# A change to a kernel

A Trainium2 kernel in raw Bass. Each change is traced through the code before it is run; then its result is given, and at the end why.

## The inputs

From the reference program:

~~~python
kernel_name = 'mk_conv_preact_d2_conv_nchw256_r2_2fc7af'
~~~

The reference program's inputs, by name, type and shape:

~~~text
x: float32 [4, 128, 48, 48]
L0_conv_w_offset: float32 [27, 128, 3, 3]
L0_conv_b_offset: float32 [27]
L0_conv_w_conv: float32 [128, 128, 3, 3]
L0_conv_b_conv: float32 [128]
L0_conv_gamma: float32 [128]
L0_conv_beta: float32 [128]
L1_conv_weight: float32 [128, 128, 3, 3]
L1_conv_bias: float32 [128]
~~~

## The kernel

This version passes the check below.

~~~python
import concourse.bass as bass
from concourse import mybir
from contextlib import ExitStack
F32 = mybir.dt.float32
I32 = mybir.dt.int32
ALU = mybir.AluOpType
ACT = mybir.ActivationFunctionType
P = 128
B, H, W = 4, 48, 48
HW = H * W
TAPS = 9
PW = W + 2
TILES = 3
CP = TILES * P
ROWS = CP // W
CHUNKS = HW // CP
ALL = B * CHUNKS
GROUP = 4
EPS = 1e-5
SIDE = H + 1
TABLE = SIDE * SIDE
ROUND = 12582912.0
NEWTON = 3
RSTEPS = 4 + 2 * NEWTON
LERPS = 3 * TILES
STEPS = 15
SHORT_STEPS = 12
BY_TILE = (0, ALL - 1)
TAP_SETS = ((0, 1, 2), (3, 4, 5), (6, 7, 8))
LAST_SETS = ((0, 1, 2), (3, 4, 5), (6, 7), (8,))
TILE_ROWS = 3
LERP = 3
LEAD = 4
PAUSE_EVERY, PAUSE_UNIT = 3, 1
SUMS, TURNS = 5, 3
IMAGES = 2
def copy_lag(c):
    return 1 if c in BY_TILE else 3
def conv_lag(c):
    return 1 if c in BY_TILE else 2
def conv_place(n, part):
    if n == 1:
        return 0, part
    return (n - 1, 0) if part == 2 else (n - 2, len(items(n - 2)) - 2 + part)
def turn_place(n):
    return (0, 3) if n == 1 else (n - 1, 1)
def index_place(n):
    return (0, 4) if n == 1 else (n - 1, 2)
def items(c):
    if c not in BY_TILE:
        return [[(k, t) for t in range(TILES)] for k in range(TAPS)]
    return [[(k, t) for k in taps] for t in range(TILES) for taps in (LAST_SETS if (c, t) == (ALL - 1, TILES - 1) else TAP_SETS)]
def first_item(c):
    return sum(len(items(i)) for i in range(c))
def pauses_to(c, i):
    n = first_item(c) + i + 1
    return n // PAUSE_EVERY if n % PAUSE_EVERY == 0 and n < first_item(ALL) - 1 else 0
def units_before(c, i):
    return c * TAPS * TILES + sum(len(units) for units in items(c)[:i])
def all_items():
    return [(c, i) for c in range(ALL) for i in range(len(items(c)))]
def last_use(c, unit):
    return next(i for i, units in enumerate(items(c)) if unit in units)
def part_count(c):
    return c + 2
def pos_step(part):
    return (SHORT_STEPS + (part - 1) * STEPS if part else 0) + 2
def landed(c, i):
    return 16 * sum(len(items(e)[i]) - (1 if pauses_to(e, i) else 0) for e in range(c + 1) if i < len(items(e)))
BANDS = 4
BR = H // BANDS
BP = BR * W
HB = BP // 2
HALF = W // 2
INV_EXTRA = (1, 3)
XN_PARTS = 3
X0 = (0, 1, 2, 4, CHUNKS)
BAND_ORDER = (1, 0, 3, 2)
MIX = 4
def build(nc, x_d, tab_d, woff_d, wconv_d, w1_d, boff_d, par_d, grid_d, out_d):
    with ExitStack() as ctx:
        def sb(name, shape, dt=F32):
            return ctx.enter_context(nc.sbuf_tensor(name, shape, dt))
        def ps(name):
            return ctx.enter_context(nc.psum_tensor(name, [P, 512], F32))
        def sem(name):
            return ctx.enter_context(nc.semaphore(name))
        x = sb("x", [P, B * HW])
        o = sb("o", [P, B * HW])
        xn = sb("xn", [P, IMAGES * PW, PW])
        g = sb("g", [P, TAPS, TILES, 4, P])
        mixed = g[:].rearrange("p k t q c -> p (k t q c)")[:, 0:MIX * PW * HALF].rearrange("p (m r w) -> p m r w", m=MIX, w=HALF)
        acc = sb("acc", [P, SUMS, TILES, P])
        cols = sb("cols", [P, TURNS, CP])
        woff = sb("woff", [P, TAPS, 27])
        wconv = sb("wconv", [P, TAPS, P])
        wcs = sb("wcs", [P, 2, TAPS, P])
        w1 = sb("w1", [P, TAPS, P])
        w1_rows = w1[:].rearrange("p (y x) c -> p y x c", x=3)
        w_mix = sb("w_mix", [P, 9, P])
        w_plus, w_minus, w_outer = (w_mix[:, i:i + 3, :] for i in (0, 3, 6))
        boff = sb("boff", [27, 1])
        params = sb("params", [P, 4])
        grid = sb("grid", [P, CHUNKS, TILES, 18])
        ident = sb("ident", [P, P])
        gavg = sb("gavg", [P, P])
        om = sb("om", [27, CP])
        mask = sb("mask", [P, TILES, 9])
        pos = sb("pos", [P, TILES, 18])
        low = sb("low", [P, TILES, 18])
        less_frac = sb("less_frac", [P, TILES, 18])
        rest = sb("rest", [P, TILES, 18])
        edge = sb("edge", [P, TILES, 18])
        inside = sb("inside", [P, TILES, 18])
        vm = sb("vm", [P, TILES, 9])
        vsum = sb("vsum", [P, TILES, 9])
        vt = sb("vt", [9, CP])
        ut = sb("ut", [9, 2, P])
        my = sb("my", [P, 2, TILES, 9])
        row = sb("row", [P, TILES, 9])
        idx = sb("idx", [P, 2, TILES, 9], I32)
        wt = sb("wt", [P, 2, 4, TILES, 9])
        bst = sb("bst", [P, 2 * BANDS, 6])
        mv = sb("mv", [P, 2])
        dev = sb("dev", [P, 2])
        gscale = sb("gscale", [P, 2 * B])
        gshift = sb("gshift", [P, 2 * B, 17])
        ost = sb("ost", [P, ALL, 6])
        last_stats = sb("last_stats", [P, 15])
        omv = sb("omv", [P, 2])
        wz = sb("wz", [P, TILES, 9])
        rq = sb("rq", [P, 4])
        eps = sb("eps", [P, 1])
        std = sb("std", [P, 2 * B + 1])
        bna = sb("bna", [P, 4])
        OMT = ps("OMT")
        VU = ps("VU")
        TP = (ps("TP0"), ps("TP1"))
        CO = (ps("CO0"), ps("CO1"))
        PA = (ps("PA0"), ps("PA1"))
        OM, OT, ST = OMT[0:27, 0:CP], OMT[:, CP:CP + 96], OMT[:, 500:502]
        VT, UT = VU[0:9, 0:CP], VU[0:9, CP:CP + P]
        MX = ((OMT, VU, *TP), (*CO, *PA))
        x0_in = [sem(f"x0{i}_in") for i in range(4)]
        xr_in = [sem(f"x{b}_in") for b in range(1, B)]
        wo_in = sem("wo_in")
        gr_in = sem("gr_in")
        wc_in = sem("wc_in")
        w1_in = sem("w1_in")
        consts = sem("consts")
        stats_in = sem("stats_in")
        dev_ready = sem("dev_ready")
        group_sums = sem("group_sums")
        gn_ready = sem("gn_ready")
        group_terms = sem("group_terms")
        xn_ready = sem("xn_ready")
        wcs_ready = sem("wcs_ready")
        u_summed = sem("u_summed")
        u_copied = sem("u_copied")
        om_ready = sem("om_ready")
        om_copied = sem("om_copied")
        om_turned = sem("om_turned")
        mask_ready = sem("mask_ready")
        idx_ready = sem("idx_ready")
        wt_ready = sem("wt_ready")
        v_ready = sem("v_ready")
        v_turned = sem("v_turned")
        v_copied = sem("v_copied")
        paused = sem("paused")
        gathered = [sem(f"gathered{i}") for i in range(max(len(items(c)) for c in range(ALL)))]
        scaled = sem("scaled")
        lerped = sem("lerped")
        turned = sem("turned")
        copied = sem("copied")
        conved = sem("conved")
        out_copied = sem("out_copied")
        index_step = sem("index_step")
        rsqrt_step = sem("rsqrt_step")
        bn_terms = sem("bn_terms")
        warm = sem("warm")
        std_ready = sem("std_ready")
        inv_ready = sem("inv_ready")
        bn_ready = sem("bn_ready")
        w_mixed = sem("w_mixed")
        relued = sem("relued")
        added = sem("added")
        summed = sem("summed")
        normed = sem("normed")
        mixed0 = sem("mixed0")
        mixed_ready = sem("mixed_ready")
        conv1 = sem("conv1")
        unmixed = sem("unmixed")
        finished = sem("finished")
        stored = sem("stored")
        block = ctx.enter_context(nc.Block())
        def interior(t, row, rows):
            return t[:, row:row + rows, 1:1 + W]
        def scale_of(n):
            return gscale[:, n:n + 1]
        def shift_of(n):
            return gshift[:, n, 8:9]
        def rows_of(t, start, n):
            return t[:, start:start + n].rearrange("p (r w) -> p r w", w=W)
        def co_bank(c, t):
            return CO[(c + t) % 2] if c == ALL - 1 and c in BY_TILE else CO[c % 2]
        def add_band(eng, b, j):
            s = b * HW + j * BP
            return eng.tensor_tensor(x[:, s:s + BP], x[:, s:s + BP], o[:, s:s + BP], ALU.add)
        def mix(eng, b, h, m):
            first, rows = (0, BR + 2) if h == 0 else (h * BR + 2, BR)
            src = xn[:, b % IMAGES * PW + first:b % IMAGES * PW + first + rows, :]
            d0, d2 = src[:, :, 0:W:2], src[:, :, 2:PW:2]
            d1, d3 = src[:, :, 1:W:2], src[:, :, 3:PW:2]
            p, q, op = ((d0, d2, ALU.subtract), (d1, d2, ALU.add), (d2, d1, ALU.subtract), (d1, d3, ALU.subtract))[m]
            return eng.tensor_tensor(mixed[:, m, first:first + rows, :], p, q, op)
        @block.sync
        def _(sp):
            for i in (0, 2):
                sp.dma_start(x[:, X0[i] * CP:X0[i + 1] * CP], x_d[:, 0, X0[i] * CP:X0[i + 1] * CP]).then_inc(x0_in[i], 16)
            sp.dma_start(woff[:], woff_d).then_inc(wo_in, 16)
            sp.dma_start(boff[:], boff_d).then_inc(wo_in, 16)
            sp.dma_start(grid[:], grid_d).then_inc(gr_in, 16)
            sp.dma_start(wconv[:], wconv_d).then_inc(wc_in, 16)
            sp.dma_start(params[:], par_d).then_inc(wc_in, 16)
            for b in range(1, B):
                if b > 1:
                    sp.wait_ge(xr_in[b - 2], 16)
                sp.dma_start(x[:, b * HW:(b + 1) * HW], x_d[:, b]).then_inc(xr_in[b - 1], 16)
            sp.dma_start(w1[:], w1_d).then_inc(w1_in, 16)
            for n in range(B * BANDS):
                sp.wait_ge(finished, 2 * n + 2)
                sp.dma_start(out_d[:, n * BP:(n + 1) * BP], x[:, n * BP:(n + 1) * BP]).then_inc(stored, 16)
            sp.wait_ge(stored, 16 * B * BANDS)
        @block.gpsimd
        def _(pl):
            xn4 = xn[:].rearrange("p (b r) w -> p b r w", b=IMAGES)
            pl.memset(wz[:], 0.0).then_inc(consts, 1)
            pl.memset(eps[:], EPS).then_inc(consts, 1)
            pl.memset(last_stats[:, 0:1], float(B * HW - 2 * P)).then_inc(consts, 1)
            pl.memset(gshift[:], 0.0).then_inc(consts, 1)
            pl.memset(gavg[:], 1.0 / GROUP).then_inc(consts, 1)
            pl.memset(ident[:], 0.0).then_inc(consts, 1)
            gv = gavg[:].rearrange("p (a b) -> p a b", b=GROUP)
            pl.wait_ge(consts, 5)
            pl.affine_select(out=gv, in_=gv, compare_op=ALU.is_ge, fill=0.0, base=0,
                             pattern=[[-GROUP, P // GROUP], [0, GROUP]], channel_multiplier=1).then_inc(consts, 1)
            pl.wait_ge(consts, 7)
            pl.affine_select(out=gv, in_=gv, compare_op=ALU.is_ge, fill=0.0, base=GROUP - 1,
                             pattern=[[GROUP, P // GROUP], [0, GROUP]], channel_multiplier=-1).then_inc(consts, 1)
            pl.affine_select(out=ident[:], in_=ident[:], compare_op=ALU.not_equal, fill=1.0, base=0,
                             pattern=[[-1, P]], channel_multiplier=1).then_inc(consts, 1)
            pl.memset(xn4[:, :, 0:PW:PW - 1, :], 0.0).then_inc(consts, 1)
            pl.memset(xn4[:, :, 1:1 + H, 0:PW:PW - 1], 0.0).then_inc(consts, 1)
            for c in range(ALL):
                pl.wait_ge(idx_ready, 1 if c == 0 else part_count(c))
                for i, units in enumerate(items(c)):
                    if c == 0 and i == len(TAP_SETS):
                        pl.wait_ge(idx_ready, 2)
                    if c:
                        used = max(last_use(c - 1, unit) for unit in units)
                        if i < len(items(c - 1)):
                            used = max(used, i)
                        pl.wait_ge(lerped, units_before(c - 1, used + 1) * LERP)
                    if first_item(c) + i >= LEAD:
                        pl.wait_ge(turned, first_item(c) + i - LEAD + 1)
                    for n, (k, t) in enumerate(units):
                        pl.indirect_dma_start(
                            out=g[:, k, t].rearrange("p q c -> p (q c)"), out_offset=None, in_=tab_d,
                            in_offset=bass.IndirectOffsetOnAxis(ap=idx[:, c % 2, t, k:k + 1], axis=0),
                        ).then_inc(paused if n == PAUSE_UNIT and pauses_to(c, i) else gathered[i], 16)
                    if pauses_to(c, i):
                        pl.wait_ge(paused, 16 * pauses_to(c, i))
            def add(b):
                for j in range(0, BANDS, 2):
                    pl.wait_ge(relued, b * BANDS + (BAND_ORDER.index(j) + 1))
                    add_band(pl, b, j).then_inc(added, 1)
            def mix_band(b, h):
                pl.wait_ge(normed, b * BANDS + (h + 1))
                if b:
                    pl.wait_ge(conv1, MIX * ((b - 1) * BANDS + min(h + 2, BANDS)))
                for m in range(MIX):
                    mix(pl, b, h, m).then_inc(mixed_ready, 1)
            add(0)
            for b in range(B - 1):
                mix_band(b, 1)
                mix_band(b, 2)
                add(b + 1)
                mix_band(b, 3)
                mix_band(b + 1, 0)
            for h in range(1, BANDS):
                mix_band(B - 1, h)
        @block.tensor
        def _(pe):
            def group_mean(n):
                pe.wait_ge(group_terms, 2 * n + 1)
                nc.tensor.matmul(ST[:, 0:1], gavg[:], mv[:, 0:1], start=True, stop=True).then_inc(group_sums, 1)
            def group_var(n):
                pe.wait_ge(group_terms, 2 * n + 2)
                nc.tensor.matmul(ST[:, 1:2], gavg[:], dev[:, 1:2], start=True, stop=True).then_inc(group_sums, 1)
            def shift_sums(b):
                pe.wait_ge(gn_ready, b + 1)
                for k in range(TAPS):
                    last = nc.tensor.matmul(UT, gshift[:, b, 8 - k:17 - k], wconv[:, k, :], start=(k == 0), stop=(k == TAPS - 1))
                last.then_inc(u_summed, 1)
            def warm_up(n):
                for _ in range(n):
                    nc.tensor.matmul(PA[0][:, 0:P], gavg[:], gavg[:], start=True, stop=True)
            def offset_conv(c, taps=range(TAPS), first=0, rows=ROWS):
                row = c // CHUNKS % IMAGES * PW + c % CHUNKS * ROWS + first
                for k in taps:
                    last = nc.tensor.matmul(OM[:, first * W:(first + rows) * W], woff[:, k, :],
                                            xn[:, row + k // 3:row + k // 3 + rows, k % 3:k % 3 + W],
                                            start=(k == 0), stop=(k == TAPS - 1))
                if taps[-1] == TAPS - 1:
                    last.then_inc(om_ready, 1)
            def turn_offsets(part, tiles=range(TILES)):
                pe.wait_ge(om_copied, part + 1)
                for t in tiles:
                    last = nc.tensor.transpose(OT[:, 32 * t:32 * t + 27], om[:, t * P:(t + 1) * P], ident[0:27, 0:27])
                last.then_inc(om_turned, 1)
            def turn_v(c):
                pe.wait_ge(v_ready, c + 1)
                for t in range(TILES):
                    last = nc.tensor.transpose(VT[:, t * P:(t + 1) * P], vsum[:, t, :], ident[:])
                last.then_inc(v_turned, 1)
            def conv_shift(c, t, lo, hi):
                if c == ALL - 1:
                    pe.wait_ge(out_copied, c + t - 1)
                elif c > 1:
                    pe.wait_ge(out_copied, c - 1)
                pe.wait_ge(u_copied, c // CHUNKS + 1)
                pe.wait_ge(v_copied, c + 1)
                nc.tensor.matmul(co_bank(c, t)[:, lo:hi], ut[:, c // CHUNKS % 2, :], vt[:, lo:hi], start=True, stop=False)
            def conv_item(c, i):
                units = items(c)[i]
                s = first_item(c) + i
                runs = [(k, t, P) for k, t in units] if c in BY_TILE else [(units[0][0], 0, CP)]
                if i == 0:
                    pe.wait_ge(wcs_ready, c // CHUNKS + 1)
                for n, (k, t, size) in enumerate(runs):
                    if k == 0:
                        conv_shift(c, t, t * P, t * P + size)
                    if n == 0:
                        pe.wait_ge(copied, s + 1)
                    last = nc.tensor.matmul(co_bank(c, t)[:, t * P:t * P + size], wcs[:, c // CHUNKS % 2, k, :], cols[:, s % TURNS, n * P:n * P + size],
                                            start=False, stop=(k == TAPS - 1))
                last.then_inc(conved, 1)
            def turn_item(c, i):
                units = items(c)[i]
                s = first_item(c) + i
                pe.wait_ge(lerped, units_before(c, i + 1) * LERP)
                if s > 1:
                    pe.wait_ge(copied, s - 1)
                for n in range(len(units)):
                    last = nc.tensor.transpose(TP[s % 2][:, n * P:(n + 1) * P], acc[:, s % SUMS, n, :], ident[:])
                last.then_inc(turned, 1)
            pe.wait_ge(consts, 8)
            warm_up(14)
            group_mean(0)
            warm_up(2)
            group_var(0)
            warm_up(7)
            pe.wait_ge(wo_in, 32)
            pe.wait_ge(xn_ready, 1)
            offset_conv(0, first=0, rows=TILE_ROWS)
            pe.wait_ge(consts, 9)
            turn_offsets(0, (0,))
            pe.wait_ge(mask_ready, 1)
            pe.wait_ge(xn_ready, 2)
            offset_conv(0, first=TILE_ROWS, rows=ROWS - TILE_ROWS)
            turn_offsets(1, (1, 2))
            pe.wait_ge(wc_in, 32)
            shift_sums(0)
            pe.wait_ge(u_copied, 1)
            turn_v(0)
            order = all_items()
            convs = 0
            for c in range(ALL):
                b, j = c // CHUNKS + 1, c % CHUNKS
                ahead = c + 1 < ALL
                prep = b < B
                for k in range(len(items(c))):
                    for n in range(c + 1, min(c + 3, ALL)):
                        for part in range(3):
                            if conv_place(n, part) != (c, k):
                                continue
                            if part == 0:
                                pe.wait_ge(wt_ready, part_count(n - 1))
                                pe.wait_ge(xn_ready, 2 * (n // CHUNKS) + XN_PARTS)
                            offset_conv(n, range(3 * part, 3 * part + 3))
                    turn_item(c, k)
                    while convs <= first_item(c) + k - conv_lag(c):
                        conv_item(*order[convs])
                        convs += 1
                    if ahead and turn_place(c + 1) == (c, k):
                        turn_offsets(part_count(c + 1) - 1)
                    if ahead and k == 6:
                        if prep and j >= 4:
                            pe.wait_ge(u_copied, b + 1)
                        turn_v(c + 1)
                    if prep and (j, k) == (2, 3):
                        pe.wait_ge(wt_ready, part_count(c + 1))
                        group_mean(b)
                    if prep and (j, k) == (2, 6):
                        group_var(b)
                    if prep and (j, k) == (4, 2):
                        pe.wait_ge(v_copied, c + 1)
                        shift_sums(b)
            for item in order[convs:]:
                conv_item(*item)
            warm_up(12)
            pe.wait_ge(relued, 1)
            warm_up(10)
            def layer1_band(n, h, stats=None):
                if n > 1:
                    pe.wait_ge(finished, 2 * (n - 1))
                for m in range(MIX):
                    if n == 0:
                        pe.wait_ge(mixed0, m + 1)
                    else:
                        pe.wait_ge(mixed_ready, MIX * (n - 1) + m + 1)
                    for ky in range(3):
                        w = (w1_rows[:, ky, 0], w_plus[:, ky], w_minus[:, ky], w1_rows[:, ky, 2])[m]
                        r = h * BR + ky
                        last = nc.tensor.matmul(MX[h % 2][m][:, 0:HB], w, mixed[:, m, r:r + BR, :], start=(ky == 0), stop=(ky == 2))
                    last.then_inc(conv1, 1)
                    if stats is not None and m == 0:
                        group_mean(stats)
                    if stats is not None and m == 2:
                        group_var(stats)
            pe.wait_ge(w_mixed, 4)
            group_mean(B)
            group_var(B)
            for b in range(B):
                for h in range(BANDS):
                    layer1_band(b * BANDS + h, h, b + B + 1 if h == 2 and b + 1 < B else None)
        @block.scalar
        def _(act):
            def norm_xn(b, part):
                first, last = (((0, TILE_ROWS + 1), (TILE_ROWS + 1, ROWS + 1), (ROWS + 1, H)) if b == 0 else ((0, ROWS + 1), (ROWS + 1, H)))[part]
                act.wait_ge(gn_ready, b + 1)
                nc.scalar.activation(interior(xn, b % IMAGES * PW + 1 + first, last - first), rows_of(x, b * HW + first * W, (last - first) * W),
                                     ACT.Identity, scale=scale_of(b), bias=shift_of(b)).then_inc(xn_ready, 1)
            def scale_weights(b):
                act.wait_ge(gn_ready, b + 1)
                act.wait_ge(wc_in, 32)
                if b > 1:
                    act.wait_ge(conved, first_item((b - 1) * CHUNKS))
                nc.scalar.activation(wcs[:, b % 2].rearrange("p k c -> p (k c)"), wconv[:].rearrange("p k c -> p (k c)"),
                                     ACT.Copy, scale=scale_of(b)).then_inc(wcs_ready, 1)
            def copy_u(b):
                act.wait_ge(u_summed, b + 1)
                nc.scalar.activation(ut[:, b % 2, :], UT, ACT.Copy).then_inc(u_copied, 1)
            def copy_offsets(part, lo=0, hi=CP):
                act.wait_ge(om_ready, part + 1)
                nc.scalar.activation(om[:, lo:hi], OM[:, lo:hi], ACT.Identity, bias=boff[:]).then_inc(om_copied, 1)
            def masks(part, lo=0, hi=TILES):
                act.wait_ge(om_turned, part + 1)
                act.wait_ge(index_step, pos_step(part))
                nc.scalar.activation(mask[:, lo:hi], OT.rearrange("p (t n) -> p t n", n=32)[:, lo:hi, 18:27], ACT.Sigmoid).then_inc(mask_ready, 1)
            def deviation_of(n):
                act.wait_ge(group_sums, 2 * n + 2)
                nc.scalar.activation(std[:, n:n + 1], ST[:, 1:2], ACT.Sqrt, bias=eps[:]).then_inc(std_ready, 1)
            def copy_v(c):
                act.wait_ge(v_turned, c + 1)
                if c:
                    act.wait_ge(conved, first_item(c - 1) + (1 if c - 1 not in BY_TILE else (TILES - 1) * len(TAP_SETS) + 1))
                nc.scalar.activation(vt[:], VT, ACT.Copy).then_inc(v_copied, 1)
            def copy_cols(c, i):
                size = len(items(c)[i]) * P
                s = first_item(c) + i
                act.wait_ge(turned, s + 1)
                if s >= TURNS:
                    act.wait_ge(conved, s - TURNS + 1)
                nc.scalar.activation(cols[:, s % TURNS, 0:size], TP[s % 2][:, 0:size], ACT.Copy).then_inc(copied, 1)
            def copy_out_tile(t):
                lo, hi = t * P, (t + 1) * P
                act.wait_ge(conved, first_item(ALL) if t == TILES - 1 else first_item(ALL - 1) + (t + 1) * len(TAP_SETS))
                nc.scalar.activation(o[:, (ALL - 1) * CP + lo:(ALL - 1) * CP + hi], co_bank(ALL - 1, t)[:, lo:hi],
                                     ACT.Identity, bias=params[:, 0:1]).then_inc(out_copied, 1)
            def copy_out(c):
                act.wait_ge(conved, first_item(c + 1))
                nc.scalar.activation(o[:, c * CP:(c + 1) * CP], CO[c % 2][:, 0:CP], ACT.Identity, bias=params[:, 0:1]).then_inc(out_copied, 1)
            def scale_item(c, i):
                s = first_item(c) + i
                act.wait_ge(gathered[i], landed(c, i))
                if pauses_to(c, i):
                    act.wait_ge(paused, 16 * pauses_to(c, i))
                if s > 1:
                    act.wait_ge(lerped, (units_before(c, i - 1) if i else units_before(c - 1, len(items(c - 1)) - 1)) * LERP)
                for n, (k, t) in enumerate(items(c)[i]):
                    nc.scalar.activation(PA[s % 2][:, n * P:(n + 1) * P], g[:, k, t, 0, :], ACT.Copy,
                                         scale=wt[:, c % 2, 0, t, k:k + 1]).then_inc(scaled, 1)
            for i in (1, 3):
                act.dma_start(x[:, X0[i] * CP:X0[i + 1] * CP], x_d[:, 0, X0[i] * CP:X0[i + 1] * CP]).then_inc(x0_in[i], 16)
            act.wait_ge(consts, 2)
            nc.scalar.activation(mask[:, 0, 0:1], wz[:, 0, 0:1], ACT.Sqrt, bias=eps[:])
            deviation_of(0)
            act.wait_ge(consts, 11)
            norm_xn(0, 0)
            nc.scalar.activation(mask[:, 2], wz[:, 2], ACT.Sigmoid).then_inc(warm, 1)
            norm_xn(0, 1)
            act.wait_ge(wo_in, 32)
            copy_offsets(0, 0, TILE_ROWS * W)
            masks(0, 0, 1)
            norm_xn(0, 2)
            copy_offsets(1, TILE_ROWS * W, CP)
            masks(1, 1, TILES)
            copy_u(0)
            act.wait_ge(wt_ready, 1)
            scale_item(0, 0)
            scale_weights(0)
            copy_v(0)
            order = all_items()
            copies = 0
            for c in range(ALL):
                b, j = c // CHUNKS + 1, c % CHUNKS
                ahead = c + 1 < ALL
                prep = b < B
                act.wait_ge(wt_ready, part_count(c))
                for k in range(1 if c == 0 else 0, len(items(c))):
                    scale_item(c, k)
                    while copies <= first_item(c) + k - copy_lag(c):
                        copy_cols(*order[copies])
                        copies += 1
                    if c and k == (1 if c in BY_TILE else 5):
                        copy_out(c - 1)
                    if c == ALL - 1 and k == 3:
                        nc.scalar.activation(rq[:, 0:1], eps[:], ACT.Sqrt, bias=eps[:]).then_inc(warm, 1)
                    if c == ALL - 1 and k in (4, 7):
                        copy_out_tile(k // len(TAP_SETS) - 1)
                    if ahead and turn_place(c + 1) == (c, k):
                        copy_offsets(part_count(c + 1) - 1)
                    if ahead and index_place(c + 1) == (c, k):
                        masks(part_count(c + 1) - 1)
                    if ahead and k == 7:
                        copy_v(c + 1)
                    if prep and (j, k) == (3, 7):
                        norm_xn(b, 0)
                    if prep and (j, k) == (4, 0):
                        norm_xn(b, 1)
                    if prep and (j, k) == (4, 2):
                        scale_weights(b)
                    if prep and (j, k) == (4, 5):
                        copy_u(b)
            for item in order[copies:]:
                copy_cols(*item)
            copy_out_tile(TILES - 1)
            def relu(b):
                for j in BAND_ORDER:
                    ob = o[:, b * HW + j * BP:b * HW + (j + 1) * BP]
                    nc.scalar.activation(ob, ob, ACT.Relu, scale=bna[:, 0:1], bias=bna[:, 1:2]).then_inc(relued, 1)
            def normalise(b):
                act.wait_ge(gn_ready, b + B + 1)
                for h in range(BANDS):
                    first, last = (h * BR + 1 if h else 0), min((h + 1) * BR + 1, H)
                    if b >= IMAGES:
                        if b > IMAGES or h:
                            act.wait_ge(mixed_ready, MIX * ((b - IMAGES) * BANDS + h))
                        else:
                            act.wait_ge(mixed0, MIX)
                    nc.scalar.activation(interior(xn, b % IMAGES * PW + first + 1, last - first), rows_of(x, b * HW + first * W, (last - first) * W),
                                         ACT.Identity, scale=scale_of(b + B), bias=shift_of(b + B)).then_inc(normed, 1)
            act.wait_ge(bn_terms, ALL + 6)
            nc.scalar.activation(std[:, 2 * B:], omv[:, 1:2], ACT.Sqrt, bias=eps[:]).then_inc(std_ready, 1)
            act.wait_ge(bn_ready, 2)
            for b in range(B):
                relu(b)
                deviation_of(b + B)
                normalise(b)
        @block.vector
        def _(dve):
            def rsqrt(n, out, var):
                done = [0]
                def step(ins):
                    done[0] += 1
                    ins.then_inc(rsqrt_step, 1)
                    dve.wait_ge(rsqrt_step, n * RSTEPS + done[0])
                v, y, t, nv = (rq[:, i:i + 1] for i in range(4))
                nc.vector.tensor_scalar(nv, var, EPS, -0.5, ALU.add, ALU.mult).then_inc(rsqrt_step, 1)
                done[0] += 1
                step(nc.vector.tensor_scalar(v, var, EPS, None, ALU.add))
                step(nc.vector.tensor_scalar(t.bitcast(I32), v.bitcast(I32), 1, None, ALU.arith_shift_right))
                step(nc.vector.tensor_scalar(y.bitcast(I32), t.bitcast(I32), -1.0, float(0x5F3759DF), ALU.mult, ALU.add))
                for i in range(NEWTON):
                    step(nc.vector.tensor_scalar(t, y, y, nv, ALU.mult, ALU.mult))
                    step(nc.vector.scalar_tensor_tensor(out if i == NEWTON - 1 else y, t, 1.5, y, ALU.add, ALU.mult))
            stats_done = [0]
            def aggregate(slots):
                dve.wait_ge(stats_in, stats_done[0])
                nc.vector.bn_aggr(mv[:], bst[:, 0:slots].rearrange("p a b -> p (a b)")).then_inc(group_terms, 1)
            def deviation(n):
                dve.wait_ge(group_sums, 2 * n + 1)
                dve.wait_ge(group_terms, 2 * n + 1)
                nc.vector.tensor_tensor(dev[:, 0:1], mv[:, 0:1], ST[:, 0:1], ALU.subtract).then_inc(dev_ready, 1)
                dve.wait_ge(dev_ready, n + 1)
                nc.vector.scalar_tensor_tensor(dev[:, 1:2], dev[:, 0:1], dev[:, 0:1], mv[:, 1:2], ALU.mult, ALU.add).then_inc(group_terms, 1)
            stds = [0]
            def inverse_std(n, out):
                stds[0] += 1
                dve.wait_ge(std_ready, stds[0])
                nc.vector.reciprocal(out, std[:, n:n + 1]).then_inc(inv_ready, 1)
                dve.wait_ge(inv_ready, stds[0] + INV_EXTRA[stds[0] > 1])
            def group_scale_std(n):
                inverse_std(n, scale_of(n))
                nc.vector.scalar_tensor_tensor(shift_of(n), ST[:, 0:1], -1.0, scale_of(n), ALU.mult, ALU.mult).then_inc(gn_ready, 1)
            def group_scale(n, nr):
                dve.wait_ge(group_sums, 2 * n + 2)
                rsqrt(nr, scale_of(n), ST[:, 1:2])
                nc.vector.scalar_tensor_tensor(shift_of(n), ST[:, 0:1], -1.0, scale_of(n), ALU.mult, ALU.mult).then_inc(gn_ready, 1)
            def statistics(b):
                for j in range(CHUNKS):
                    if b == 0 and j in X0:
                        dve.wait_ge(x0_in[X0.index(j)], 16)
                    nc.vector.bn_stats(bst[:, j, :], x[:, b * HW + j * CP:b * HW + (j + 1) * CP]).then_inc(stats_in, 1)
                stats_done[0] += CHUNKS
                aggregate(CHUNKS)
            steps = [0]
            def indices(c, part, lo=0, hi=TILES):
                def step(ins):
                    steps[0] += 1
                    ins.then_inc(index_step, 1)
                    dve.wait_ge(index_step, steps[0])
                assert steps[0] + 2 == pos_step(part)
                s = steps[0]
                b, j = divmod(c, CHUNKS)
                ot = OT.rearrange("p (t n) -> p t n", n=32)
                n = slice(lo, hi)
                mv_y, mv_x = less_frac[:, n, 0:9], less_frac[:, n, 9:18]
                dve.wait_ge(om_turned, part + 1)
                nc.vector.scalar_tensor_tensor(low[:, n], ot[:, n, 0:18], -0.5, grid[:, j, n], ALU.add, ALU.add).then_inc(index_step, 1)
                nc.vector.scalar_tensor_tensor(pos[:, n], grid[:, j, n], -ROUND, ot[:, n, 0:18], ALU.add, ALU.add).then_inc(index_step, 1)
                dve.wait_ge(index_step, s + 1)
                nc.vector.tensor_scalar(low[:, n], low[:, n], ROUND - 1.0, ROUND + H - 1.0, ALU.max, ALU.min).then_inc(index_step, 1)
                dve.wait_ge(index_step, s + 2)
                nc.vector.tensor_scalar(pos[:, n], pos[:, n], -1.0, float(H), ALU.max, ALU.min).then_inc(index_step, 1)
                dve.wait_ge(index_step, s + 3)
                nc.vector.tensor_scalar(row[:, n], low[:, n, 0:9], -ROUND, float(SIDE), ALU.add, ALU.mult).then_inc(index_step, 1)
                dve.wait_ge(index_step, s + 5)
                nc.vector.scalar_tensor_tensor(idx[:, c % 2, n], low[:, n, 9:18], float(b * TABLE + SIDE + 1) - ROUND, row[:, n], ALU.add, ALU.add).then_inc(idx_ready, 1)
                nc.vector.scalar_tensor_tensor(less_frac[:, n], low[:, n], -ROUND, pos[:, n], ALU.add, ALU.subtract).then_inc(index_step, 1)
                steps[0] = s + 6
                dve.wait_ge(index_step, s + 6)
                step(nc.vector.tensor_scalar(rest[:, n], less_frac[:, n], 1.0, None, ALU.add))
                dve.wait_ge(mask_ready, part + 1)
                nc.vector.tensor_tensor(my[:, 0, n], mask[:, n], rest[:, n, 0:9], ALU.mult).then_inc(index_step, 1)
                steps[0] += 1
                step(nc.vector.scalar_tensor_tensor(my[:, 1, n], mask[:, n], -1.0, mv_y, ALU.mult, ALU.mult))
                for q in range(4):
                    if q % 2:
                        last = nc.vector.scalar_tensor_tensor(wt[:, c % 2, q, n], my[:, q // 2, n], -1.0, mv_x, ALU.mult, ALU.mult)
                    else:
                        last = nc.vector.tensor_tensor(wt[:, c % 2, q, n], my[:, q // 2, n], rest[:, n, 9:18], ALU.mult)
                    if q < 3:
                        last.then_inc(index_step, 1)
                        steps[0] += 1
                last.then_inc(wt_ready, 1)
                if hi < TILES:
                    return
                step(nc.vector.tensor_scalar(edge[:], pos[:], -1.0, float(H), ALU.mult, ALU.add))
                step(nc.vector.scalar_tensor_tensor(inside[:], pos[:], 1.0, edge[:], ALU.add, ALU.min))
                step(nc.vector.scalar_tensor_tensor(vm[:], inside[:, :, 0:9], 1.0, mask[:], ALU.min, ALU.mult))
                if c:
                    dve.wait_ge(v_turned, c)
                nc.vector.scalar_tensor_tensor(vsum[:], inside[:, :, 9:18], 1.0, vm[:], ALU.min, ALU.mult).then_inc(v_ready, 1)
            def tile_statistics(t):
                dve.wait_ge(out_copied, ALL + t)
                out = last_stats[:, 3 + 6 * (t - 1):9 + 6 * (t - 1)] if t else ost[:, ALL - 1, :]
                lo = (ALL - 1) * CP + t * P
                nc.vector.bn_stats(out, o[:, lo:lo + P]).then_inc(bn_terms, 1)
            def out_statistics(c):
                dve.wait_ge(out_copied, c + 1)
                nc.vector.bn_stats(ost[:, c, :], o[:, c * CP:(c + 1) * CP]).then_inc(bn_terms, 1)
            def lerp_item(c, i):
                units = items(c)[i]
                s = first_item(c) + i
                done = units_before(c, i)
                dve.wait_ge(gathered[i], landed(c, i))
                if pauses_to(c, i):
                    dve.wait_ge(paused, 16 * pauses_to(c, i))
                dve.wait_ge(scaled, done + len(units))
                for q in range(1, 4):
                    for n, (k, t) in enumerate(units):
                        if q > 1:
                            dve.wait_ge(lerped, done * LERP + (q - 2) * len(units) + n + 1)
                        if q == 3 and n == 0 and s >= SUMS:
                            dve.wait_ge(turned, s - SUMS + 1)
                        a = PA[s % 2][:, n * P:(n + 1) * P]
                        nc.vector.scalar_tensor_tensor(acc[:, s % SUMS, n, :] if q == 3 else a, g[:, k, t, q, :],
                                                       wt[:, c % 2, q, t, k:k + 1], a, ALU.mult, ALU.add).then_inc(lerped, 1)
            statistics(0)
            deviation(0)
            y, t, nv = (rq[:, i:i + 1] for i in range(1, 4))
            dve.wait_ge(group_sums, 2)
            dve.wait_ge(std_ready, 1)
            nc.vector.tensor_scalar(nv, ST[:, 1:2], EPS, -0.5, ALU.add, ALU.mult).then_inc(inv_ready, 1)
            inverse_std(0, y)
            nc.vector.tensor_scalar(t, y, y, nv, ALU.mult, ALU.mult).then_inc(inv_ready, 1)
            dve.wait_ge(inv_ready, 3)
            nc.vector.scalar_tensor_tensor(scale_of(0), t, 1.5, y, ALU.add, ALU.mult).then_inc(inv_ready, 1)
            dve.wait_ge(inv_ready, 4)
            nc.vector.scalar_tensor_tensor(shift_of(0), ST[:, 0:1], -1.0, scale_of(0), ALU.mult, ALU.mult).then_inc(gn_ready, 1)
            dve.wait_ge(gr_in, 16)
            dve.wait_ge(warm, 1)
            indices(0, 0, 0, 1)
            indices(0, 1, 1, TILES)
            for c in range(ALL):
                b, j = c // CHUNKS + 1, c % CHUNKS
                prep = b < B
                for k in range(len(items(c))):
                    lerp_item(c, k)
                    if c and k == (2 if c in BY_TILE else 7):
                        out_statistics(c - 1)
                    if c == ALL - 1 and k == 4:
                        tile_statistics(0)
                    if c == ALL - 1 and k == 5:
                        dve.wait_ge(bn_terms, ALL)
                        nc.vector.bn_aggr(omv[:], ost[:].rearrange("p a b -> p (a b)")).then_inc(bn_terms, 1)
                    if c == ALL - 1 and k == 6:
                        dve.wait_ge(bn_terms, ALL + 1)
                        nc.vector.tensor_scalar(last_stats[:, 1:2], omv[:, 0:1], 1.0, None, ALU.mult).then_inc(bn_terms, 1)
                        nc.vector.tensor_scalar(last_stats[:, 2:3], omv[:, 1:2], float(B * HW - 2 * P), None, ALU.mult).then_inc(bn_terms, 1)
                    if c == ALL - 1 and k == 7:
                        tile_statistics(1)
                    if c + 1 < ALL and index_place(c + 1) == (c, k):
                        indices(c + 1, part_count(c + 1) - 1)
                    if prep and (j, k) == (1, 5):
                        dve.wait_ge(xr_in[b - 1], 16)
                        statistics(b)
                    if prep and (j, k) == (2, 5):
                        deviation(b)
                    if prep and (j, k) == (3, 5):
                        group_scale(b, b - 1)
                    if c == ALL - 2 and k == 6:
                        dve.wait_ge(w1_in, 16)
                        nc.vector.tensor_scalar(w_outer, w1_rows[:, :, 0], 0.5, None, ALU.mult).then_inc(w_mixed, 1)
                        dve.wait_ge(w_mixed, 1)
                        nc.vector.scalar_tensor_tensor(w_outer, w1_rows[:, :, 2], 0.5, w_outer, ALU.mult, ALU.add).then_inc(w_mixed, 1)
                        dve.wait_ge(w_mixed, 2)
                        nc.vector.scalar_tensor_tensor(w_plus, w1_rows[:, :, 1], 0.5, w_outer, ALU.mult, ALU.add).then_inc(w_mixed, 1)
                        nc.vector.scalar_tensor_tensor(w_minus, w1_rows[:, :, 1], -0.5, w_outer, ALU.mult, ALU.add).then_inc(w_mixed, 1)
            tile_statistics(TILES - 1)
            dve.wait_ge(bn_terms, ALL + 4 + 1)
            dve.wait_ge(wc_in, 32)
            nc.vector.bn_aggr(omv[:], last_stats[:]).then_inc(bn_terms, 1)
            inverse_std(2 * B, bna[:, 2:3])
            nc.vector.scalar_tensor_tensor(bna[:, 3:4], bna[:, 2:3], -1.0, params[:, 1:2], ALU.mult, ALU.mult).then_inc(bn_terms, 1)
            nc.vector.tensor_tensor(bna[:, 0:1], bna[:, 2:3], params[:, 1:2], ALU.mult).then_inc(bn_ready, 1)
            dve.wait_ge(bn_terms, ALL + 7)
            nc.vector.scalar_tensor_tensor(bna[:, 1:2], omv[:, 0:1], bna[:, 3:4], params[:, 2:3], ALU.mult, ALU.add).then_inc(bn_ready, 1)
            def sums(b):
                def pieces(j):
                    for i in range(2):
                        s = b * HW + j * BP + i * HB
                        nc.vector.bn_stats(bst[:, 2 * j + i, :], x[:, s:s + HB]).then_inc(stats_in, 1)
                for j in range(1, BANDS, 2):
                    dve.wait_ge(relued, b * BANDS + (BAND_ORDER.index(j) + 1))
                    add_band(nc.vector, b, j).then_inc(summed, 1)
                    dve.wait_ge(summed, b * (BANDS // 2) + (j // 2 + 1))
                    pieces(j)
                for j in range(0, BANDS, 2):
                    dve.wait_ge(added, b * (BANDS // 2) + (j // 2 + 1))
                    pieces(j)
                stats_done[0] += 2 * BANDS
                aggregate(2 * BANDS)
            def finish(n, h):
                pairs = x[:, n * BP:(n + 1) * BP].rearrange("p (i two) -> p i two", two=2)
                even, odd = pairs[:, :, 0], pairs[:, :, 1]
                m0, m1, m2, m3 = (t[:, 0:HB] for t in MX[h % 2])
                s = n * 4
                dve.wait_ge(conv1, MIX * n + 2)
                nc.vector.scalar_tensor_tensor(even, m1, params[:, 3:4], even, ALU.add, ALU.add).then_inc(unmixed, 1)
                nc.vector.scalar_tensor_tensor(odd, m1, params[:, 3:4], odd, ALU.add, ALU.add).then_inc(unmixed, 1)
                dve.wait_ge(unmixed, s + 1)
                nc.vector.tensor_tensor(even, even, m0, ALU.add).then_inc(unmixed, 1)
                dve.wait_ge(conv1, MIX * n + 3)
                dve.wait_ge(unmixed, s + 2)
                nc.vector.tensor_tensor(odd, odd, m2, ALU.subtract).then_inc(unmixed, 1)
                dve.wait_ge(unmixed, s + 3)
                nc.vector.tensor_tensor(even, even, m2, ALU.add).then_inc(finished, 1)
                dve.wait_ge(conv1, MIX * n + 4)
                dve.wait_ge(unmixed, s + 4)
                nc.vector.tensor_tensor(odd, odd, m3, ALU.subtract).then_inc(finished, 1)
            sums(0)
            deviation(B)
            group_scale_std(B)
            dve.wait_ge(normed, 1)
            for m in range(MIX):
                mix(nc.vector, 0, 0, m).then_inc(mixed0, 1)
            for b in range(B - 1):
                finish(b * BANDS, 0)
                sums(b + 1)
                finish(b * BANDS + 1, 1)
                deviation(b + B + 1)
                group_scale_std(b + B + 1)
                finish(b * BANDS + 2, 2)
                finish(b * BANDS + 3, 3)
            for h in range(BANDS):
                finish((B - 1) * BANDS + h, h)
def kernel(x, L0_conv_w_offset, L0_conv_b_offset, L0_conv_w_conv, L0_conv_b_conv, L0_conv_gamma, L0_conv_beta,
           L1_conv_weight, L1_conv_bias):
    import numpy as np
    import concourse.bacc as bacc
    from concourse.bass_utils import run_bass_kernel_spmd as run
    def taps_first(w):
        return np.ascontiguousarray(np.transpose(w, (1, 2, 3, 0))).reshape(P, TAPS, w.shape[0])
    order = [2 * k for k in range(9)] + [2 * k + 1 for k in range(9)] + list(range(18, 27))
    n = np.arange(HW).reshape(CHUNKS * TILES, P).T
    k = np.arange(TAPS)
    gy = (n // W)[:, :, None] + (k // 3 - 1)[None, None, :]
    gx = (n % W)[:, :, None] + (k % 3 - 1)[None, None, :]
    grid = (np.concatenate([gy, gx], axis=2) + ROUND).astype(np.float32).reshape(P, CHUNKS, TILES, 18)
    tokens = np.pad(np.transpose(np.asarray(x), (0, 2, 3, 1)), ((0, 0), (1, 1), (1, 1), (0, 0)))
    corners = [tokens[:, y:y + SIDE, z:z + SIDE] for y in range(2) for z in range(2)]
    arrays = {
        "x_dram": np.ascontiguousarray(np.transpose(np.asarray(x), (1, 0, 2, 3))).reshape(P, B, HW),
        "corner_table": np.ascontiguousarray(np.stack(corners, axis=3)).reshape(B * TABLE, 4 * P),
        "woff_dram": taps_first(np.asarray(L0_conv_w_offset)[order]),
        "wconv_dram": taps_first(np.asarray(L0_conv_w_conv)),
        "w1_dram": taps_first(np.asarray(L1_conv_weight)),
        "boff_dram": np.ascontiguousarray(np.asarray(L0_conv_b_offset)[order]).reshape(27, 1),
        "par_dram": np.ascontiguousarray(np.stack([np.asarray(v) for v in (
            L0_conv_b_conv, L0_conv_gamma, L0_conv_beta, L1_conv_bias)], axis=1)),
        "grid_dram": grid,
    }
    nc = bacc.Bacc("TRN2", target_bir_lowering=False, num_devices=1)
    aps = [nc.dram_tensor(name, a.shape, F32, kind="ExternalInput").ap() for name, a in arrays.items()]
    out = nc.dram_tensor("out_dram", (P, B * HW), F32, kind="ExternalOutput").ap()
    build(nc, *aps, out)
    r = run(nc, [arrays], core_ids=[0])
    y = r.results[0]["out_dram"].reshape(P, B, H, W)
    return np.ascontiguousarray(np.transpose(y, (1, 0, 2, 3)))
~~~

## The check

Each version is built for the chip and then run in the instruction-level simulator with its race detector on. The run must end, and the outputs must be finite and agree with the reference within bounds. A version can fail by a data race, a semaphore race, a deadlock, NaN or inf, wrong values, a read of memory that it has not written, or a refusal by the build. The simulator fills memory that was never written with NaN and refuses most reads of bytes that still belong to an earlier tile.

## Change 1, to the kernel above

~~~diff
--- before.py
+++ after.py
@@ -38,10 +38,16 @@
     return 1 if c in BY_TILE else 3
 def conv_lag(c):
     return 1 if c in BY_TILE else 2
-def conv_place(n, part):
-    if n == 1:
-        return 0, part
-    return (n - 1, 0) if part == 2 else (n - 2, len(items(n - 2)) - 2 + part)
+SPREAD = {3: (0,), 4: (1,), 5: (2,), 6: (3,), 7: (4, 5), 8: (6, 7)}
+LAST_TAPS = (8,)
+def offset_taps(c, i):
+    if c == 0 and i < 3:
+        return 1, tuple(range(3 * i, 3 * i + 3))
+    if i == 0 and c + 1 < ALL:
+        return c + 1, LAST_TAPS
+    if c + 2 < ALL and i in SPREAD:
+        return c + 2, SPREAD[i]
+    return None, ()
 def turn_place(n):
     return (0, 3) if n == 1 else (n - 1, 1)
 def index_place(n):
@@ -138,7 +144,7 @@
         TP = (ps("TP0"), ps("TP1"))
         CO = (ps("CO0"), ps("CO1"))
         PA = (ps("PA0"), ps("PA1"))
-        OM, OT, ST = OMT[0:27, 0:CP], OMT[:, CP:CP + 96], OMT[:, 500:502]
+        OM, OT = OMT[0:27, 0:CP], OMT[:, CP:CP + 96]
         VT, UT = VU[0:9, 0:CP], VU[0:9, CP:CP + P]
         MX = ((OMT, VU, *TP), (*CO, *PA))
         x0_in = [sem(f"x0{i}_in") for i in range(4)]
@@ -195,6 +201,8 @@
         block = ctx.enter_context(nc.Block())
         def interior(t, row, rows):
             return t[:, row:row + rows, 1:1 + W]
+        def group_stats(n):
+            return (VU if n < B else OMT)[:, 500:502]
         def scale_of(n):
             return gscale[:, n:n + 1]
         def shift_of(n):
@@ -293,10 +301,10 @@
         def _(pe):
             def group_mean(n):
                 pe.wait_ge(group_terms, 2 * n + 1)
-                nc.tensor.matmul(ST[:, 0:1], gavg[:], mv[:, 0:1], start=True, stop=True).then_inc(group_sums, 1)
+                nc.tensor.matmul(group_stats(n)[:, 0:1], gavg[:], mv[:, 0:1], start=True, stop=True).then_inc(group_sums, 1)
             def group_var(n):
                 pe.wait_ge(group_terms, 2 * n + 2)
-                nc.tensor.matmul(ST[:, 1:2], gavg[:], dev[:, 1:2], start=True, stop=True).then_inc(group_sums, 1)
+                nc.tensor.matmul(group_stats(n)[:, 1:2], gavg[:], dev[:, 1:2], start=True, stop=True).then_inc(group_sums, 1)
             def shift_sums(b):
                 pe.wait_ge(gn_ready, b + 1)
                 for k in range(TAPS):
@@ -380,14 +388,12 @@
                 ahead = c + 1 < ALL
                 prep = b < B
                 for k in range(len(items(c))):
-                    for n in range(c + 1, min(c + 3, ALL)):
-                        for part in range(3):
-                            if conv_place(n, part) != (c, k):
-                                continue
-                            if part == 0:
-                                pe.wait_ge(wt_ready, part_count(n - 1))
-                                pe.wait_ge(xn_ready, 2 * (n // CHUNKS) + XN_PARTS)
-                            offset_conv(n, range(3 * part, 3 * part + 3))
+                    n, taps = offset_taps(c, k)
+                    if taps and taps[0] == 0:
+                        pe.wait_ge(wt_ready, part_count(n - 1))
+                        pe.wait_ge(xn_ready, 2 * (n // CHUNKS) + XN_PARTS)
+                    if taps:
+                        offset_conv(n, taps)
                     turn_item(c, k)
                     while convs <= first_item(c) + k - conv_lag(c):
                         conv_item(*order[convs])
@@ -399,7 +405,6 @@
                             pe.wait_ge(u_copied, b + 1)
                         turn_v(c + 1)
                     if prep and (j, k) == (2, 3):
-                        pe.wait_ge(wt_ready, part_count(c + 1))
                         group_mean(b)
                     if prep and (j, k) == (2, 6):
                         group_var(b)
@@ -460,7 +465,7 @@
                 nc.scalar.activation(mask[:, lo:hi], OT.rearrange("p (t n) -> p t n", n=32)[:, lo:hi, 18:27], ACT.Sigmoid).then_inc(mask_ready, 1)
             def deviation_of(n):
                 act.wait_ge(group_sums, 2 * n + 2)
-                nc.scalar.activation(std[:, n:n + 1], ST[:, 1:2], ACT.Sqrt, bias=eps[:]).then_inc(std_ready, 1)
+                nc.scalar.activation(std[:, n:n + 1], group_stats(n)[:, 1:2], ACT.Sqrt, bias=eps[:]).then_inc(std_ready, 1)
             def copy_v(c):
                 act.wait_ge(v_turned, c + 1)
                 if c:
@@ -592,7 +597,7 @@
             def deviation(n):
                 dve.wait_ge(group_sums, 2 * n + 1)
                 dve.wait_ge(group_terms, 2 * n + 1)
-                nc.vector.tensor_tensor(dev[:, 0:1], mv[:, 0:1], ST[:, 0:1], ALU.subtract).then_inc(dev_ready, 1)
+                nc.vector.tensor_tensor(dev[:, 0:1], mv[:, 0:1], group_stats(n)[:, 0:1], ALU.subtract).then_inc(dev_ready, 1)
                 dve.wait_ge(dev_ready, n + 1)
                 nc.vector.scalar_tensor_tensor(dev[:, 1:2], dev[:, 0:1], dev[:, 0:1], mv[:, 1:2], ALU.mult, ALU.add).then_inc(group_terms, 1)
             stds = [0]
@@ -603,11 +608,11 @@
                 dve.wait_ge(inv_ready, stds[0] + INV_EXTRA[stds[0] > 1])
             def group_scale_std(n):
                 inverse_std(n, scale_of(n))
-                nc.vector.scalar_tensor_tensor(shift_of(n), ST[:, 0:1], -1.0, scale_of(n), ALU.mult, ALU.mult).then_inc(gn_ready, 1)
+                nc.vector.scalar_tensor_tensor(shift_of(n), group_stats(n)[:, 0:1], -1.0, scale_of(n), ALU.mult, ALU.mult).then_inc(gn_ready, 1)
             def group_scale(n, nr):
                 dve.wait_ge(group_sums, 2 * n + 2)
-                rsqrt(nr, scale_of(n), ST[:, 1:2])
-                nc.vector.scalar_tensor_tensor(shift_of(n), ST[:, 0:1], -1.0, scale_of(n), ALU.mult, ALU.mult).then_inc(gn_ready, 1)
+                rsqrt(nr, scale_of(n), group_stats(n)[:, 1:2])
+                nc.vector.scalar_tensor_tensor(shift_of(n), group_stats(n)[:, 0:1], -1.0, scale_of(n), ALU.mult, ALU.mult).then_inc(gn_ready, 1)
             def statistics(b):
                 for j in range(CHUNKS):
                     if b == 0 and j in X0:
@@ -693,13 +698,13 @@
             y, t, nv = (rq[:, i:i + 1] for i in range(1, 4))
             dve.wait_ge(group_sums, 2)
             dve.wait_ge(std_ready, 1)
-            nc.vector.tensor_scalar(nv, ST[:, 1:2], EPS, -0.5, ALU.add, ALU.mult).then_inc(inv_ready, 1)
+            nc.vector.tensor_scalar(nv, group_stats(0)[:, 1:2], EPS, -0.5, ALU.add, ALU.mult).then_inc(inv_ready, 1)
             inverse_std(0, y)
             nc.vector.tensor_scalar(t, y, y, nv, ALU.mult, ALU.mult).then_inc(inv_ready, 1)
             dve.wait_ge(inv_ready, 3)
             nc.vector.scalar_tensor_tensor(scale_of(0), t, 1.5, y, ALU.add, ALU.mult).then_inc(inv_ready, 1)
             dve.wait_ge(inv_ready, 4)
-            nc.vector.scalar_tensor_tensor(shift_of(0), ST[:, 0:1], -1.0, scale_of(0), ALU.mult, ALU.mult).then_inc(gn_ready, 1)
+            nc.vector.scalar_tensor_tensor(shift_of(0), group_stats(0)[:, 0:1], -1.0, scale_of(0), ALU.mult, ALU.mult).then_inc(gn_ready, 1)
             dve.wait_ge(gr_in, 16)
             dve.wait_ge(warm, 1)
             indices(0, 0, 0, 1)
~~~

### Trace

1. The hunks, in order.
 - Hunk 1: `conv_place` is replaced by `SPREAD`, `LAST_TAPS` and `offset_taps(c, i)`, which place the nine offset-conv taps of chunk n on items of earlier chunks.
 - Hunk 2: `ST` is dropped from OMT columns 500:502.
 - Hunk 3: `group_stats(n)` gives columns 500:502 of VU for n < 4 and of OMT otherwise.
 - Hunk 4: `group_mean` and `group_var` write there.
 - Hunk 5: the PE loop issues `offset_conv(n, taps)` from `offset_taps`, with waits on `wt_ready` and `xn_ready` when the first tap is 0.
 - Hunk 6: the wait `wt_ready >= part_count(c + 1)` before `group_mean(b)` is removed.
 - Hunks 7 to 10: Scalar and Vector read the statistics through `group_stats(n)`.

2. Constants. HW = 2304, CP = 384, CHUNKS = 6, ALL = 24. `items(0)` has 3 tiles × 3 tap sets = 9 entries, a middle chunk has 9, and chunk 23 has 10. `part_count(c)` = c + 2.

3. Tap coverage. Chunk 1 gets taps 0-2, 3-5, 6-8 at (0,0), (0,1), (0,2). Chunk 2 gets tap 0 at (0,3), 1 at (0,4), 2 at (0,5), 3 at (0,6), 4-5 at (0,7), 6-7 at (0,8), and 8 at (1,0). A middle chunk n = 12 gets taps 0-7 over (10,3) to (10,8) and tap 8 at (11,0). The last, n = 23, starts at (21,3) and ends at (22,0). At c = 22, `c + 2 < ALL` is false, so nothing is left open. Every chunk gets all nine taps once, and only tap 8 increments `om_ready`.

4. Is an open accumulation cleared in OMT? The Trainium skill's PSUM page states that a `first_mm` write clears bits over the bank in each quadrant written. The transposes of `turn_offsets(part_count(c + 1) - 1)` write OT in the same bank, at `turn_place` = (c,1) for c ≥ 1. The group for c+1 closes at (c,0) and the group for c+2 opens at (c,3), so a middle chunk is safe. `group_mean` at (2,3) and `group_var` at (2,6) now fall inside an open group, but they target VU. For c = 0 the turn place differs: `turn_place(1)` = (0, 3). There tap 0 of chunk 2 and the turn of chunk 1 share an item, which needs the waits traced.

5. The waits at (0,3) on PE. The loop body runs `n, taps = offset_taps(c, k)` first. With c = 0, i = 3: `i < 3` fails, `i == 0` fails, and `3 in SPREAD` gives (2, (0,)). As `taps[0] == 0`, PE executes `pe.wait_ge(wt_ready, part_count(n - 1))`, that is `wt_ready >= 3`.

6. Who raises `wt_ready` to 3? Only `indices` increments it, once per call, through `last.then_inc(wt_ready, 1)`. `indices(0, 0, 0, 1)` and `indices(0, 1, 1, TILES)` give 2. The third is `indices(1, 2)`, run by Vector at `index_place(1)` = (0, 4). It begins with `dve.wait_ge(om_turned, part + 1)`, that is `om_turned >= 3`.

7. Who raises `om_turned` to 3? `turn_offsets(0, (0,))` and `turn_offsets(1, (1, 2))` before the loop give 2. The third is `turn_offsets(part_count(1) - 1)` at PE (0,3), under `turn_place(c + 1) == (c, k)`. In the loop body that line follows the offset conv, `turn_item` and the conv items. PE therefore reaches it only after its wait for `wt_ready >= 3` passes.

8. Can another path break the cycle? PE's instruction stream is one program, and its waits are met in order. The PE reordering described on the TensorE page only pulls LDWEIGHTS ahead; it does not carry a transpose past an earlier semaphore wait. No other engine increments `om_turned`. Scalar's `masks(2)` at (0,4) waits on the same `om_turned >= 3`. The replaced code put part 0 of chunk 2 at (0, 9 - 3 + 1) = (0,7) by `len(items(0)) - 2 + 0`, well after the turn at (0,3), so its wait could be met. The new place makes PE wait on work that depends on its own later instruction: a closed cycle, at the first chunk, on every schedule.

9. Correction to the index arithmetic in step 8: `len(items(0)) - 2 + 0` is 9 - 2 = 7 directly. The conclusion stands.

10. The statistics in VU, initial use. UT occupies VU partitions 0-8, columns 384:512, so columns 500:502 overlap it. Does `shift_sums(0)` destroy statistics still needed? It waits for `gn_ready >= 1`, which the last reader of `group_stats(0)`, the `shift_of(0)` instruction, raises. For b = 1, `group_scale` reads at (3,5) and `shift_sums` runs at (4,2) behind `gn_ready >= 2`. That is closed.

11. `turn_v(3)` at (2,6) against Vector's read of the mean in `deviation(1)` at (2,5): `turn_item(2, 6)` waits on `lerped` for item 6, which Vector issues after `deviation` has waited on `dev_ready`. That is ordered.

12. `group_var(1)` at (2,6) against Scalar's `copy_v(3)`: PE issues `turn_v(c + 1)` first, raising `v_turned`, then `group_var` writes VU column 501 on all quadrants. Scalar reads VT, VU partitions 0-8, once `v_turned` arrives. `group_var` waits only on `group_terms >= 4`, not on `v_copied`. The skill's PSUM page says different engines on one bank and quadrant collide even at disjoint columns. This is an unordered pair, possible in chunk 2, but the run does not get that far.

13. Hunk 6: the removed wait guarded OT readers in OMT. `group_mean` no longer writes OMT there, and the earlier `copy_v(2)` is complete by `conv_shift(2)` at (2,2), which waits `v_copied >= 3`. It leaves no gap for the mean.

14. Weighing. Two faults were found: an unordered VU bank access at chunk 2, and a cycle at PE (0,3) where `wt_ready >= 3` needs `om_turned >= 3`, which needs PE past that wait. The cycle is certain and comes first, so the forecast is a hang in chunk 0.

Verdict before the run: it deadlocks (chance of passing: 2 in 100).

### Result

The version deadlocked.

~~~text
DeadlockException: Deadlock detected!
simulate(): machine quiescent with 13 timeline(s) still parked — deadlock:
  Core 0: DVE waits for PE, PE waits for DVE.
  Core 0: DVE is stuck at I-7583 (TensorScalarPtr, kernel.py:636): om_turned (Sem123) is 2 and must be >= 3. PE I-2804 (Matmult, kernel.py:327) would add 1, but comes 11 instructions after I-2790, where PE is stuck; 22 more instructions would add to it.
  Core 0: PE is stuck at I-2790 (EventSemaphore, just before kernel.py:319): wt_ready (Sem126) is 2 and must be >= 3. DVE I-7604 (TensorScalarPtr, kernel.py:656) would add 1, but comes 14 instructions after I-7583, where DVE is stuck; 22 more instructions would add to it.
  Core 0: SP is stuck at I-66 (DMACopy, kernel.py:240): finishe
~~~

## Trying a fix

Steps 5 to 8 found it: PE, parked at I-2790 on `wt_ready` 2 of 3, must pass before I-2804 raises the `om_turned` that DVE awaits at I-7583. Chunk 2's taps must return to (0,7). Step 12's unordered `group_var` is mended too. The SP line is cut.

~~~diff
--- before.py
+++ after.py
@@ -40,4 +40,5 @@
     return 1 if c in BY_TILE else 2
 SPREAD = {3: (0,), 4: (1,), 5: (2,), 6: (3,), 7: (4, 5), 8: (6, 7)}
+FIRST_SPREAD = {7: (0, 1, 2, 3), 8: (4, 5, 6, 7)}
 LAST_TAPS = (8,)
 def offset_taps(c, i):
@@ -46,6 +47,7 @@
     if i == 0 and c + 1 < ALL:
         return c + 1, LAST_TAPS
-    if c + 2 < ALL and i in SPREAD:
-        return c + 2, SPREAD[i]
+    spread = SPREAD if c else FIRST_SPREAD
+    if c + 2 < ALL and i in spread:
+        return c + 2, spread[i]
     return None, ()
 def turn_place(n):
@@ -401,4 +403,6 @@
                     if ahead and turn_place(c + 1) == (c, k):
                         turn_offsets(part_count(c + 1) - 1)
+                    if prep and (j, k) == (2, 6):
+                        group_var(b)
                     if ahead and k == 6:
                         if prep and j >= 4:
@@ -407,6 +411,4 @@
                     if prep and (j, k) == (2, 3):
                         group_mean(b)
-                    if prep and (j, k) == (2, 6):
-                        group_var(b)
                     if prep and (j, k) == (4, 2):
                         pe.wait_ge(v_copied, c + 1)
~~~

Chunk 2 now opens at (0,7), after the turn at (0,3) and Vector's indices at (0,4), and still gets nine taps. Later chunks open at (c,3), after indices at (c,2). `group_var` now precedes `turn_v`, so `copy_v` reads VU only after both writes, and Vector's deviation is already finished. The remaining risk is a hidden bank access in VU or OMT; the traced waits order the known ones, so a pass is expected. Chance of passing: 88 in 100.

The patched version passed the check.

The check passed, so the cycle is cured and no second fault showed. The patched version was not run on a chip. Chunk 2 gives up the spread from (0,3) on: it gets four taps at each of (0,7) and (0,8). "must return to (0,7)" is too strong: an item such as (0,5) also follows the turn. The `group_var` move orders step 12's pair but was not tested alone.

## Why change 1 failed

The deciding rule comes from the code: one instruction stream meets its waits in order, and no other engine increments `om_turned`. Before the change, `conv_place(2, 0)` put the `wt_ready` wait at (0,7), after the turn that it depends on. A chip would hang as well; the Trainium skill's hang page names unsatisfiable semaphore waits as a cause.

The trace in hindsight. Steps 5 to 8 decided it and hold. The expression "9 - 3 + 1" in step 8 was already replaced in step 9 by 9 - 2 + 0, with the same value, 7.

The second suspicion, step 12, stays open for the failing version, which did not run that far. The patched version orders that pair: `group_var` stays at (2,6) but comes before `turn_v(3)` on PE, and `copy_v(3)` waits for that later transpose.

To carry over. When instructions that carry a wait are moved earlier in one engine's stream, trace each awaited increment back through the other engines and check that it does not depend on an instruction later in that same stream, especially in the first iteration where placements such as `turn_place(1)` differ.
